# Three-layer graph network with edge attention and typed node update

A Trainium2 kernel in raw Bass, and a series of changes to it. Each change is traced through the code, then its result is given.

The kernel passes messages over 50,000 nodes and 25,000 edges in phases that the engines close with `barrier`, and `pairs` runs each phase's units with two buffer slots, `k` = 0 and 1. SP loads and stores chunks of 1,024 nodes, GpSimd gathers and scatters rows by index, and ScalarE evacuates transposes and applies activations. For every edge tile VectorE writes a one-hot matrix into `onehot[:, s, :]`, and the PE multiplies it with the three parts of `msg`, which accumulates sums per node in `psA[k]`. The MLP rows of a chunk come out in `psR[k]`, from which VectorE adds bias, residual or layer norm into `hout`. Counting semaphores such as `oh_used`, `rows_taken`, `in_st` and `hd_free` hold back each reuse of a slot until its earlier reader has finished.

## The inputs

The reference program's inputs, by name, type and shape:

~~~text
x: float32 [50000, 64]
src: int32 [25000]
dst: int32 [25000]
edge_attr_16: float32 [25000, 16]
edge_attr_32: float32 [25000, 32]
edge_type_3: int32 [25000]
node_type_2: int32 [50000]
L0_gnn_W_in: float32 [64, 64]
L0_gnn_b_in: float32 [64]
L0_gnn_W_edge: float32 [32, 64]
L0_gnn_b_edge: float32 [64]
L0_gnn_mlp_W: float32 [3, 4, 64, 64]
L0_gnn_mlp_b: float32 [3, 4, 64]
L0_gnn_W_out: float32 [64, 64]
L0_gnn_b_out: float32 [64]
L1_gnn_W1: float32 [2, 64, 64]
L1_gnn_b1: float32 [2, 64]
L1_gnn_W2: float32 [2, 64, 64]
L1_gnn_b2: float32 [2, 64]
L1_gnn_W3: float32 [2, 64, 64]
L1_gnn_b3: float32 [2, 64]
L1_gnn_W4: float32 [2, 64, 64]
L1_gnn_b4: float32 [2, 64]
L1_gnn_W5: float32 [3, 16, 64]
L1_gnn_b5: float32 [3, 64]
~~~

## The kernel

This version passes the check below. Parts that the changes do not touch are left out, as marked.

~~~python
from contextlib import ExitStack
import concourse.bass as bass
import concourse.mybir as mybir
fp32 = mybir.dt.float32
bf16 = mybir.dt.bfloat16
fp16 = mybir.dt.float16
i32 = mybir.dt.int32
ALU = mybir.AluOpType
ACT = mybir.ActivationFunctionType
AX = mybir.AxisListType
P = 128
N, E, F = 50000, 25000, 64
ED0, ED1, NT, ET = 32, 16, 2, 3
LAYERS, DEPTH = 3, 4
BUCKET = 512
SUB = BUCKET // P
LOG_BUCKET = BUCKET.bit_length() - 1
NB = -(-N // BUCKET)
NCH = NB // 2
NP = NB * BUCKET
C = 2 * SUB
TE = -(-E // P)
G = 4
NG = TE // G
NBP = NB + 1
LASTP = (N - (NB - 1) * BUCKET) // SUB
ELAST = E - (P - 1) * TE
RS = 2 + ED0
RD = 4 + ED1
XW = 2 * F + 2
ZW = 4 + ET + ET * ED1
EPS = 1e-5
HEAD_DIM = 16.0
assert NCH == NG and NCH % 2 == 1 and TE % G == 0 and NB % 2 == 0 and ELAST > 0
class Chain:
    def __init__(self, eng, sem, per_unit):
        self.eng, self.sem, self.per_unit, self.n, self.base = eng, sem, per_unit, 0, 0
    def start(self, unit):
        self.base, self.n = unit * self.per_unit, 0
    def __call__(self, ins):
        self.n += 1
        ins.then_inc(self.sem, 1)
        self.eng.wait_ge(self.sem, self.base + self.n)
    def end(self):
        assert self.n == self.per_unit, self.n
def pairs(eng, units, body):
    body(0, 0, 0)
    body(1, 1, 0)
    with eng.Fori(1, units // 2) as i:
        for k in range(2):
            body(i * 2 + k, k, i)
    if units % 2:
        body(units - 1, 0, units // 2)
def free(eng, sem, value):
    if not isinstance(value, int) or value > 0:
        eng.wait_ge(sem, value)
def after(k, i):
    return (1, i) if k == 0 else (0, i + 1)
def gnn_program(nc, x, src, dst, ea16, ea32, etype, ntype, W_in, b_in, W_edge, b_edge, mlp_W, mlp_b,
                W_out, b_out, W1, b1, W2, b2, W3, b3, W4, b4, W5, b5, out, stop_at=99):
    ctx = ExitStack()
    with ctx:
        ctx.enter_context(nc.allow_non_contiguous_dma("small parameter vectors laid over partitions"))
        def sb(name, shape, dt=fp32):
            return ctx.enter_context(nc.sbuf_tensor(name, shape, dt))
        def sem(name):
            return ctx.enter_context(nc.semaphore(name))
        recS_d = nc.dram_tensor("recS_d", [P * TE, RS], fp32, kind="Internal")
        recD_d = nc.dram_tensor("recD_d", [P * TE, RD], fp32, kind="Internal")
        h_d = [nc.dram_tensor(f"h{i}_d", [NP, F], fp32, kind="Internal") for i in range(2)]
        xt_d = nc.dram_tensor("xt_d", [NP, XW], fp32, kind="Internal")
# ... lines 72 to 114 left out
        def carve(n):
            cut[0] += n
            assert cut[0] <= NBP * TE
            return arenaA[:, cut[0] - n:cut[0]]
# ... lines 119 to 126 left out
        O = carve(2 * G * 3 * F).rearrange("p (k t w) -> p k t w", k=2, w=3 * F)
# ... lines 128 to 135 left out
        X = sb("X", [P, 2, C * F])
# ... lines 137 to 148 left out
        sq = arenaA[:, tail + TE * ED1:tail + TE * ED1 + C * F]
        assert 2 * C * (XW + F) <= TE * ED1 and tail + TE * ED1 + C * F <= NBP * TE
        onehot = sb("onehot", [P, 2, SUB * P], bf16)
        stat = sb("stat", [P, 8, C])
        mslot = sb("mslot", [P, 2 * C])
        ps = [ctx.enter_context(nc.psum_tensor(f"ps{i}", [P, 512], fp32)) for i in range(8)]
        psA, psT, psM, psR = ps[0:2], ps[2], ps[3:5], ps[5:7]
        psO = ps[3:5]
        def sem2(name):
            return [sem(f"{name}{k}") for k in range(2)]
        phase_done = sem("phase_done")
        cleared, consts, loaded_w, loaded_e, loaded_n = (sem(n) for n in ("cleared", "consts", "loaded_w", "loaded_e", "loaded_n"))
        id_zero, eaD_clear, loaded_ea = sem("id_zero"), sem("eaD_clear"), sem("loaded_ea")
        counts_ready, prefix_ready, sort_step = sem("counts_ready"), sem("prefix_ready"), sem("sort_step")
        NSORT = 32
        def credits(eng):
            for s in range(2):
                eng.sem_inc(oh_used[1][s], 1)
                eng.sem_inc(oh_used[4][s], 1)
        def barrier(eng, n):
            eng.drain().then_inc(phase_done, 1)
            eng.wait_ge(phase_done, 5 * n)
        def chunk_of(t, c, width):
            return t[bass.ds(c * (2 * BUCKET), 2 * BUCKET), :].rearrange("(h p j) f -> p h (j f)", h=2, p=P)
        def halves(t):
            return t.rearrange("p (h w) -> p h w", h=2)
        def wide(t, n=C):
            return t.rearrange("p (j f) -> p j f", j=n)
        def row(v, n=C):
            return v.unsqueeze(1).to_broadcast([P, n, F])
        def earlier(n):
            return (n - 1) * NCH if 1 <= n <= LAYERS else 0
        def used(n, k):
            return (n - 1) * (NCH // 2 + 1 - k) if 1 <= n <= LAYERS else 0
        def sets(make, name):
            a, b, c = make(name + "_in"), make(name + "_gin"), make(name + "_typed")
            return [a, b, b, b, c]
        def one(name):
            s = sem(name)
            return [s] * 4
# ... lines 189 to 201 left out
        rows_ready = sets(sem2, "rows_ready")
        rows_taken = sets(sem2, "rows_taken")
        A_ready = sets(sem2, "sums_ready")
        x_ready, out_ready = sets(sem, "x_ready"), sets(sem, "out_ready")
        oh_ready, oh_used = sets(sem2, "onehot_ready"), sets(sem2, "onehot_used")
        kb_step = sets(sem, "keyb_step")
        ln_step, var_ready, std_ready = ([sem(f"{w}{n}") for n in range(2)] for w in ("ln_step", "var_ready", "std_ready"))
        z_ready, e1_tr, e1_T, e1_mm, e1_O, num_ready, exp_ready = (sem(w) for w in ("z_ready", "e1_tr", "e1_T", "e1_mm", "e1_O", "num_ready", "exp_ready"))
        e1_step, masks_in, alone_waits = sem("e1_step"), sem("masks_in"), sem("alone_waits")
        NW = [0]
        NLN = 7
        block = ctx.enter_context(nc.Block())
        def bounds(eng, n, b):
            tab, l = (tabS, n - 1) if n <= LAYERS else (tabD, 0)
            most = (l + 1) * (TE + NB)
            v = [eng.value_load(tab[0:1, l, bass.ds(b, 1), j:j + 1].rearrange("p b j -> p (b j)"),
                                min_val=0, max_val=[most, most, TE - 1][j]) for j in range(3)]
            return v
        def alone(eng, s, value):
            if not isinstance(value, int):
                eng.wait_ge(s, value)
                eng.sem_inc(alone_waits, 1)
            elif value > 0:
                eng.wait_ge(s, value)
        def tile_of(eng, t0, it0, it, s):
            t = nc.s_assert_within(t0 + (it - it0) * 2 + s, 0, TE,
                                   skip_runtime_bounds_check_because="a bucket's last iteration holds its last tile, or that and the padding tile")
            return eng.snap(t)
        @block.sync
        def _(sp):
            credits(sp)
            sp.wait_ge(cleared, 2)
            def w(out_ap, in_ap):
                sp.dma_start(out_ap, in_ap).then_inc(loaded_w, 16)
                NW[0] += 16
            def edges(out_ap, in_ap, done):
                a = 112
                v = in_ap[0:(P - 1) * TE].rearrange("(p t) -> p t", t=TE) if len(in_ap.shape) == 1 else in_ap[0:(P - 1) * TE, :].rearrange("(p t) f -> p t f", t=TE)
                sp.dma_start(out_ap[0:a], v[0:a]).then_inc(done, 16)
                sp.dma_start(out_ap[a:P - 1], v[a:P - 1]).then_inc(done, 16)
                last = in_ap[(P - 1) * TE:E].unsqueeze(0)
                sp.dma_start(out_ap[P - 1:P, 0:ELAST], last).then_inc(done, 16)
# ... lines 244 to 276 left out
            def load(t, width, dest, done, c, k):
                sp.dma_start(halves(dest), chunk_of(t, c, width)).then_inc(done[k], 16)
            def load_partial(t, dest, done, k):
                first = (NB - 2) * BUCKET
                sp.dma_start(halves(dest)[:, 0, :], t[first:first + BUCKET, :].rearrange("(p j) f -> p (j f)", p=P)).then_inc(done[k], 16)
                sp.dma_start(halves(dest)[0:LASTP, 1, :], t[first + BUCKET:N, :].rearrange("(p j) f -> p (j f)", j=SUB)).then_inc(done[k], 16)
            def loads_and_stores(n, first_load, later_load, store, free):
                first_load(0, 0)
                first_load(1, 1)
                def body(c, k, i):
                    free(c)
                    later_load(c + 2, k)
                    store(c, k)
# ... lines 290 to 296 left out
                for k in range(2):
                    sp.wait_ge(in_st[n][k], 16 * (NCH // 2 + 1 - k + used(n, k)) + (16 if n == 4 and k == 0 else 0))
            def store_h(n, t, width, src_t):
                def store(c, k):
                    sp.wait_ge(out_ready[n], c + 1 + earlier(n))
                    sp.dma_start(chunk_of(t, c, width), halves(src_t[:, k, :])).then_inc(in_st[n][k], 16)
                return store
            def load_x(dest, done):
                def go(c, k):
                    if isinstance(c, int) and c == NCH - 1:
                        load_partial(x, dest[:, k, :], done, k)
                    else:
                        load(x, F, dest[:, k, :], done, c, k)
                return go
# ... lines 311 to 313 left out
            for l in range(LAYERS):
# ... lines 315 to 324 left out
                def load_h(c, k):
                    load(h_d[l % 2], F, hin[:, k, :], in_ld[n], c, k)
                    if last:
                        lx(c, k)
                st = store_h(n, xt_d, XW, xtout) if last else store_h(n, h_d[(l + 1) % 2], F, hout)
                loads_and_stores(n, load_h, load_h, st, lambda c: sp.wait_ge(out_ready[n] if last else x_ready[n], c + 1 + earlier(n)))
                barrier(sp, 4 + 2 * l)
            sp.dma_start(recD, recD_d[:, :].rearrange("(p t) r -> p (t r)", t=TE)).then_inc(rec_back[1], 16)
            sp.wait_ge(rec_back[1], 16)
            barrier(sp, 9)
            def load_t(c, k):
                sp.dma_start(xin[:, k].rearrange("p (h j) w -> p h (j w)", h=2), chunk_of(xt_d, c, XW)).then_inc(in_ld[4][k], 16)
            def store_out(c, k):
                sp.wait_ge(out_ready[4], c + 1)
                if isinstance(c, int) and c == NCH - 1:
                    first = (NB - 2) * BUCKET
                    sp.dma_start(out[first:first + BUCKET, :].rearrange("(p j) f -> p (j f)", p=P), hout[:, k, 0:SUB * F]).then_inc(in_st[4][k], 16)
                    sp.dma_start(out[first + BUCKET:N, :].rearrange("(p j) f -> p (j f)", j=SUB), hout[0:LASTP, k, SUB * F:C * F]).then_inc(in_st[4][k], 16)
                else:
                    sp.dma_start(chunk_of(out, c, F), halves(hout[:, k, :])).then_inc(in_st[4][k], 16)
            loads_and_stores(4, load_t, load_t, store_out, lambda c: sp.wait_ge(out_ready[4], c + 1))
            barrier(sp, 10)
        @block.gpsimd
        def _(gp):
# ... lines 349 to 365 left out
            def scatter(n, dest, width, g, k, i):
                alone(gp, rec_ready[n], (g + 1) * (4 if n == 0 else 6))
                for t in range(G):
                    gp.indirect_dma_start(out=dest[:, :], out_offset=bass.IndirectOffsetOnAxis(ap=islot[:, k, t:t + 1], axis=0),
                                          in_=rslot[:, k, t * width:(t + 1) * width], in_offset=None).then_inc(rec_sent[n][k], 16)
            def all_sent(n):
                for k in range(2):
                    gp.wait_ge(rec_sent[n][k], 16 * G * (NG // 2 + 1 - k))
# ... lines 374 to 376 left out
            for l in range(LAYERS):
# ... lines 378 to 380 left out
                def gather(g, k, i):
                    alone(gp, gathered[l][k], 16 * G * (i + used(l + 1, k)))
                    gp.tensor_copy(islot[:, k, :], gidx[:, bass.ds(g * G, G)]).then_inc(idx_slot[l], 1)
                    gp.wait_ge(idx_slot[l], g + 1 + earlier(l + 1))
                    alone(gp, hd_free[l][k], i + used(l + 1, k))
                    for t in range(G):
                        gp.indirect_dma_start(out=hd[:, k, t * F:(t + 1) * F], out_offset=None, in_=h_d[l % 2][:, :],
                                              in_offset=bass.IndirectOffsetOnAxis(ap=islot[:, k, t:t + 1], axis=0)).then_inc(gathered[l][k], 16)
                pairs(gp, NG, gather)
                barrier(gp, 3 + 2 * l)
                def chunk(c, k, i):
                    if l == 0:
                        scatter(1, recD_d, RD, c, k, i)
                    alone(gp, rows_taken[l + 1][k], i + 1 + used(l + 1, k))
                    gp.tensor_scalar(hout[:, k, :], hout[:, k, :], 0.0, None, ALU.max).then_inc(out_ready[l + 1], 1)
                if l < LAYERS - 1:
                    pairs(gp, NCH, chunk)
# ... lines 398 to 401 left out
            def gather2(g, k, i):
                alone(gp, gathered[3][k], 32 * G * i)
                gp.tensor_copy(islot[:, k, :], gidx[:, bass.ds(g * G, G)]).then_inc(idx_slot[3], 1)
                gp.tensor_copy(islot2[:, k, :], gidx2[:, bass.ds(g * G, G)]).then_inc(idx_slot[3], 1)
                gp.wait_ge(idx_slot[3], 2 * (g + 1))
                alone(gp, hd_free[3][k], i)
                for t in range(G):
                    for dest, sl in ((xs, islot), (xd, islot2)):
                        gp.indirect_dma_start(out=dest[:, k, t, :], out_offset=None, in_=xt_d[:, :],
                                              in_offset=bass.IndirectOffsetOnAxis(ap=sl[:, k, t:t + 1], axis=0)).then_inc(gathered[3][k], 16)
# ... lines 412 to 415 left out
        def _(dve):
            V = nc.vector
# ... lines 418 to 492 left out
            def record(n, g, k, i):
                alone(dve, rec_sent[n][k], 16 * G * i)
                at = bass.ds(g * G, G)
                width = RS if n == 0 else RD
                r = rslot[:, k, 0:G * width].rearrange("p (t r) -> p t r", t=G)
                ri = r.bitcast(i32)
                place = placeS if n == 0 else placeD
                V.tensor_copy(islot[:, k, :], place[:, at]).then_inc(rec_ready[n], 1)
                if n == 0:
                    V.tensor_copy(r[:, :, 0], src_i[:, at]).then_inc(rec_ready[n], 1)
                    V.tensor_scalar(ri[:, :, 1], dst_i[:, at], float(N - 1), None, ALU.min).then_inc(rec_ready[n], 1)
                    V.tensor_copy(r[:, :, 2:RS], eaS[:, at, :]).then_inc(rec_ready[n], 1)
                else:
                    V.tensor_copy(r[:, :, 0], dst_i[:, at]).then_inc(rec_ready[n], 1)
                    V.tensor_scalar(ri[:, :, 1], dst_i[:, at], float(N - 1), None, ALU.min).then_inc(rec_ready[n], 1)
                    V.tensor_scalar(ri[:, :, 2], src_i[:, at], float(N - 1), None, ALU.min).then_inc(rec_ready[n], 1)
                    V.tensor_copy(r[:, :, 3], et_i[:, at]).then_inc(rec_ready[n], 1)
                    V.tensor_copy(r[:, :, 4:RD], eaD[:, at, :]).then_inc(rec_ready[n], 1)
            def project(c, k, i):
                record(0, c, k, i)
                dve.wait_ge(rows_ready[0][k], i + 1)
                free(dve, in_st[0][k], 16 * i)
                V.tensor_tensor(wide(hout[:, k, :]), wide(psR[k][:, :]), row(bin_r[:, :]), ALU.add).then_inc(out_ready[0], 1)
            pairs(dve, NCH, project)
            barrier(dve, 2)
            def onehots(n, half, c):
                b = c * 2 + half
                it0, it1, t0 = bounds(dve, n, b)
                V.tensor_scalar(keyb[:, half, :], key[:, :], bfirst[:, bass.ds(b, 1)], None, ALU.subtract).then_inc(kb_step[n], 1)
                alone(dve, kb_step[n], b + 1 + 2 * earlier(n))
                with dve.Fori(it0, it1) as it:
                    for s in range(2):
                        t = tile_of(dve, t0, it0, it, s)
                        dve.wait_ge(oh_used[n][s], it + 1)
                        V.tensor_scalar(onehot[:, s, :], pat[:, :, :].rearrange("p j q -> p (j q)"), keyb[:, half, bass.ds(t, 1)], None,
                                        ALU.is_equal).then_inc(oh_ready[n][s], 1)
            def norm(chain, n, y, dest):
                y3 = wide(y)
                mean, var, std, rstd = (stat[:, j, :] for j in range(4))
                chain(V.tensor_reduce(out=mean, in_=y3, axis=AX.X, op=ALU.add))
                chain(V.tensor_scalar(mean, mean, 1.0 / F, None, ALU.mult))
                chain(V.tensor_tensor(y3, y3, mean.unsqueeze(2).to_broadcast([P, C, F]), ALU.subtract))
                chain(V.tensor_tensor(sq, y, y, ALU.mult))
                V.tensor_reduce(out=var, in_=wide(sq), axis=AX.X, op=ALU.add).then_inc(var_ready[n], 1)
                dve.wait_ge(std_ready[n], norm.unit + 1)
                chain(V.reciprocal(rstd, std))
                chain(V.tensor_tensor(dest, y3, rstd.unsqueeze(2).to_broadcast([P, C, F]), ALU.mult))
            for l in range(LAYERS):
# ... lines 541 to 545 left out
                def message(g, k, i):
                    at = bass.ds(g * (G * F), G * F)
                    if l == 0:
                        dve.wait_ge(ea_mm, g + 1)
                        V.tensor_tensor(wide(e_all[:, at], G), wide(psR[k][:, 0:G * F], G), row(bedge_r[:, :], G), ALU.add).then_inc(ea_done, 1)
                        dve.wait_ge(ea_done, g + 1)
                    s = X[:, k, C * F // 2:C * F]
                    parts = msg[:, bass.ds(g * (G * 3 * F), G * 3 * F)].rearrange("p (t a f) -> p t a f", a=3, f=F)
                    dve.wait_ge(gathered[l][k], 16 * G * (i + 1 + used(l + 1, k)))
                    V.tensor_tensor(s, hd[:, k, :], e_all[:, at], ALU.add).then_inc(hd_free[l][k], 1)
                    dve.wait_ge(hd_free[l][k], i + 1 + used(l + 1, k))
                    dve.sem_inc(msg_sum[l], 1)
                    dve.wait_ge(msg_hi[l], g + 1 + earlier(l + 1))
                    V.scalar_tensor_tensor(out=wide(s, G), in0=wide(s, G), scalar=0.0, in1=parts[:, :, 0, :], op0=ALU.max, op1=ALU.subtract).then_inc(msg_r1[l], 1)
                    dve.wait_ge(msg_mid[l], g + 1 + earlier(l + 1))
                    V.tensor_tensor(parts[:, :, 2, :], wide(s, G), parts[:, :, 1, :], ALU.subtract)
# ... lines 562 to 566 left out
                if l == 0:
                    V.memset(eaD[96:P, :, :], 0.0).then_inc(eaD_clear, 1)
                    dve.wait_ge(loaded_ea, 48)
                def add_self(c, k, i):
                    dve.wait_ge(A_ready[n][k], i + 1 + used(n, k))
                    dve.wait_ge(in_ld[n][k], 16 * (i + 1 + used(n, k)))
                    V.tensor_tensor(X[:, k, :], psA[k][:, :], hin[:, k, :], ALU.add).then_inc(x_ready[n], 1)
                def finish(c, k, i):
                    dve.wait_ge(rows_ready[n][k], i + 1 + used(n, k))
                    free(dve, in_st[n][k], 16 * (i + used(n, k)))
                    if not last:
                        V.tensor_tensor(wide(hout[:, k, :]), wide(psR[k][:, :]), row(bmlp_r[:, l, :]), ALU.add).then_inc(rows_taken[n][k], 1)
                        return
                    chain.start(c)
                    y = hout[:, k, :]
                    chain(V.tensor_tensor(wide(y), wide(psR[k][:, :]), row(bout_r[:, :]), ALU.add))
                    dve.sem_inc(rows_taken[n][k], 1)
                    part = 16 if isinstance(c, int) and c == NCH - 1 else 0
                    dve.wait_ge(xr_ld[k], 16 * (i + 1) + part)
                    chain(V.tensor_tensor(y, y, xres[:, k, :], ALU.add))
                    norm.unit = c
                    norm(chain, 0, y, wide(y))
                    xt3 = xtout[:, k, :].rearrange("p (j w) -> p j w", w=XW)
                    mc = m[:, bass.ds(c * 2, 2), :, :].rearrange("p b j a -> p (b j) a")
                    for a in range(NT):
                        chain(V.tensor_tensor(xt3[:, :, a * F:(a + 1) * F], wide(y), mc[:, :, a:a + 1].to_broadcast([P, C, F]), ALU.mult))
                    chain(V.tensor_scalar(xt3[:, :, 2 * F:XW], mc, 1.0, None, ALU.mult))
                    chain.end()
                    dve.sem_inc(out_ready[n], 1)
                for h in range(2):
                    onehots(n, h, 0)
                add_self(0, 0, 0)
                def chunk(c, k, i):
                    if l == 0:
                        record(1, c, k, i)
                    for h in range(2):
                        onehots(n, h, c + 1)
                    add_self(c + 1, *after(k, i))
                    finish(c, k, i)
                pairs(dve, NCH - 1, chunk)
                if l == 0:
                    record(1, NG - 1, 0, NG // 2)
                finish(NCH - 1, 0, NCH // 2)
                barrier(dve, 4 + 2 * l)
            dve.wait_ge(rec_back[1], 16)
            V.tensor_copy(key[:, 0:TE], recD3[:, :, 0])
            V.tensor_copy(gidx2[:, :], recD3.bitcast(i32)[:, :, 1]).then_inc(idx_ready[3], 1)
            V.tensor_copy(gidx[:, :], recD3.bitcast(i32)[:, :, 2]).then_inc(idx_ready[3], 1)
            ech = Chain(dve, e1_step, 13)
            def edge_inputs(g, k, i):
                alone(dve, gathered[3][k], 32 * G * (i + 1))
                alone(dve, hd_free[3][k], i)
                V.tensor_copy(z[:, k, :, 0:2], xs[:, k, :, 2 * F:XW]).then_inc(z_ready, 1)
                V.tensor_copy(z[:, k, :, 2:4], xd[:, k, :, 2 * F:XW]).then_inc(z_ready, 1)
                r = recD3[:, bass.ds(g * G, G), :]
                oh = z[:, k, :, 4:4 + ET]
                V.tensor_tensor(oh, r[:, :, 3:4].to_broadcast([P, G, ET]), bid[:, 0:ET].unsqueeze(1).to_broadcast([P, G, ET]), ALU.is_equal).then_inc(z_ready, 1)
                dve.wait_ge(z_ready, g * 4 + 3)
                zz = z[:, k, :, 4 + ET:ZW].rearrange("p t (a f) -> p t a f", a=ET)
                V.tensor_tensor(zz, r[:, :, 4:RD].unsqueeze(2).to_broadcast([P, G, ET, ED1]),
                                oh.unsqueeze(3).to_broadcast([P, G, ET, ED1]), ALU.mult).then_inc(z_ready, 1)
# ... lines 628 to 651 left out
            def edges(g, k, i):
                edge_inputs(g + 1, *after(k, i))
                edge_messages(g, k, i)
            pairs(dve, NG - 1, edges)
            edge_messages(NG - 1, 0, NG // 2)
            barrier(dve, 9)
            chain = Chain(dve, ln_step[1], 9)
            def result(c, k, i):
                chain.start(c)
                dve.wait_ge(A_ready[4][k], i + 1)
                free(dve, in_st[4][k], 16 * i)
                y = hout[:, k, :]
                chain(V.tensor_tensor(wide(y), wide(psA[k][:, :]), xin[:, k, :, 0:F], ALU.add))
                dve.sem_inc(rows_taken[4][k], 1)
                chain(V.tensor_tensor(wide(y), wide(y), xin[:, k, :, F:2 * F], ALU.add))
                norm.unit = c
                norm(chain, 1, y, wide(y))
                chain(V.tensor_copy(stat[:, 6, 0:1], stat[:, 6, 0:1]))
                chain.end()
                dve.sem_inc(out_ready[4], 1)
            for h in range(2):
                onehots(4, h, 0)
            def final(c, k, i):
                for h in range(2):
                    onehots(4, h, c + 1)
                result(c, k, i)
            pairs(dve, NCH - 1, final)
            result(NCH - 1, 0, NCH // 2)
            barrier(dve, 10)
        @block.scalar
        def _(act):
            A = nc.scalar
            barrier(act, 1)
            def project(c, k, i):
                act.wait_ge(pe_stage[0], c + 1)
                free(act, rows_ready[0][k], i)
                A.copy(xT[:, k, :], ps[2 + k][:, :]).then_inc(act_stage[0], 1)
            pairs(act, NCH, project)
            barrier(act, 2)
            for l in range(LAYERS):
                if l == 0:
                    act.wait_ge(rec_back[0], 16)
                def message(g, k, i):
                    if l == 0:
                        slot = X[:, k, 0:G * ED0]
                        A.copy(slot.rearrange("p (t f) -> p t f", t=G), recS3[:, bass.ds(g * G, G), 2:RS]).then_inc(ea_slot, 1)
                        act.wait_ge(ea_tr, g + 1)
                        A.copy(xT[:, k, 0:P], ps[3 + k][:, 0:P]).then_inc(ea_T, 1)
                    parts = msg[:, bass.ds(g * (G * 3 * F), G * 3 * F)].rearrange("p (t a f) -> p t a f", a=3, f=F)
                    s = wide(X[:, k, C * F // 2:C * F], G)
                    act.wait_ge(msg_sum[l], g + 1 + earlier(l + 1))
                    A.activation(parts[:, :, 0, :], s, ACT.Relu).then_inc(msg_hi[l], 1)
                    act.wait_ge(msg_r1[l], g + 1 + earlier(l + 1))
                    A.copy(parts[:, :, 1, :], s).then_inc(msg_mid[l], 1)
                pairs(act, NG, message)
# ... lines 707 to 711 left out
                def chunk(c, k, i):
                    act.wait_ge(pe_stage[n], first + c * stages + 1)
                    A.copy(xT[:, 0, :], psT[:, :]).then_inc(act_stage[n], 1)
                    for j in range(stages - 1):
                        act.wait_ge(pe_stage[n], first + c * stages + 2 + j)
                        A.activation(xT[:, (j + 1) % 2, :], psM[j % 2][:, :], ACT.Relu,
                                     bias=bmlp_c[:, l * DEPTH + j:l * DEPTH + j + 1]).then_inc(act_stage[n], 1)
                    if last:
                        act.wait_ge(var_ready[0], c + 1)
                        A.activation(stat[:, 2, :], stat[:, 1, :], ACT.Sqrt, bias=eps[:, :], scale=1.0 / F).then_inc(std_ready[0], 1)
                pairs(act, NCH, chunk)
                barrier(act, 4 + 2 * l)
            def edges(g, k, i):
                act.wait_ge(e1_tr, g + 1)
                A.copy(xsT, ps[0][:, :]).then_inc(e1_T, 1)
                A.copy(xdT, ps[1][:, :]).then_inc(e1_T, 1)
                A.copy(zT[0:ZW, :], ps[2][0:ZW, :]).then_inc(e1_T, 1)
                act.wait_ge(e1_mm, g + 1)
                for h in range(2):
                    A.copy(O[:, k, 2 * h:2 * h + 2, :], psO[h][:, 0:6 * F].rearrange("p (t w) -> p t w", t=2))
                act.drain().then_inc(e1_O, 1)
                act.wait_ge(num_ready, g + 1)
                A.activation(stat[:, 3, 0:G], stat[:, 2, 0:G], ACT.Exp).then_inc(exp_ready, 1)
            pairs(act, NG, edges)
            barrier(act, 9)
            def typed(c):
                A.copy(mslot[:, :], m[:, bass.ds(c * 2, 2), :, :].rearrange("p b j a -> p (b j a)")).then_inc(masks_in, 1)
                act.wait_ge(pe_stage[4], c + 1)
                A.copy(xmT[:, 0:512], ps[2][:, :]).then_inc(act_stage[4], 1)
                A.copy(xmT[:, 512:1024], ps[3][:, :]).then_inc(act_stage[4], 1)
                A.copy(mT[0:2 * C, :], ps[4][0:2 * C, 0:P]).then_inc(act_stage[4], 1)
            def std(c):
                act.wait_ge(var_ready[1], c + 1)
                A.activation(stat[:, 2, :], stat[:, 1, :], ACT.Sqrt, bias=eps[:, :], scale=1.0 / F).then_inc(std_ready[1], 1)
            typed(0)
            def final(c, k, i):
                typed(c + 1)
                std(c)
# ... lines 750 to 753 left out
        def _(pe):
            T = nc.tensor
# ... lines 756 to 761 left out
            def turn(dest, source):
                for q in range(4):
                    last = T.transpose(dest[:, q * P:(q + 1) * P], source[:, q * P:(q + 1) * P], ident[:, :])
                return last
            def rows(dest, source, weight):
                for q in range(4):
                    last = T.matmul(dest[:, q * P:(q + 1) * P], source[:, q * P:(q + 1) * P], weight, start=True, stop=True)
                return last
            def project(c, k, i):
                part = 16 if isinstance(c, int) and c == NCH - 1 else 0
                pe.wait_ge(in_ld[0][k], 16 * (i + 1) + part)
                turn(ps[2 + k], hin[:, k, :]).then_inc(pe_stage[0], 1)
                pe.wait_ge(act_stage[0], c + 1)
                free(pe, out_ready[0], 2 * i)
                rows(psR[k], xT[:, k, :], Win[:, :]).then_inc(rows_ready[0][k], 1)
            pairs(pe, NCH, project)
            barrier(pe, 2)
            def scattered(n, half, c, k):
                b = c * 2 + half
                it0, it1, t0 = bounds(pe, n, b)
                with pe.Fori(it0, it1) as it:
                    for s in range(2):
                        t = tile_of(pe, t0, it0, it, s) * (3 * F)
                        pe.wait_ge(oh_ready[n][s], it + 1)
                        for j in range(SUB):
                            at = half * SUB * F + j * F
                            for a in range(3):
                                mm = T.matmul(psA[k][:, at:at + F], onehot[:, s, j * P:(j + 1) * P],
                                              msg[:, bass.ds(t + a * F, F)], start=False, stop=False, skip_group_check=True)
                        mm.then_inc(oh_used[n][s], 1)
            def open_sums(k):
                T.matmul(psA[k][:, :], zeros[:, 0:P], zeros[:, :], start=True, stop=False, skip_group_check=True)
            def close_sums(n, k):
                T.matmul(psA[k][:, 0:F], zeros[:, 0:P], zeros[:, 0:F], start=False, stop=True, skip_group_check=True).then_inc(A_ready[n][k], 1)
            for l in range(LAYERS):
                def edge_part(g, k, i):
                    pe.wait_ge(ea_slot, g + 1)
                    T.transpose(ps[3 + k][:, 0:P], X[:, k, 0:G * ED0], ident[:, :]).then_inc(ea_tr, 1)
                    pe.wait_ge(ea_T, g + 1)
                    free(pe, ea_done, 2 * i)
                    T.matmul(psR[k][:, 0:G * F], xT[:, k, 0:P], Wedge[:, :, :].rearrange("p t f -> p (t f)"), start=True, stop=True).then_inc(ea_mm, 1)
                if l == 0:
                    pairs(pe, NG, edge_part)
                barrier(pe, 3 + 2 * l)
                n = l + 1
                last = l == LAYERS - 1
                stages = DEPTH + (1 if last else 0)
                first = l * NCH * DEPTH
                def mlp(c, j):
                    pe.wait_ge(act_stage[n], first + c * stages + 1 + j)
                    T.matmul(psM[j % 2][:, :], Wmlp[:, l * DEPTH + j, :], xT[:, j % 2, :], start=True, stop=True).then_inc(pe_stage[n], 1)
                def chunk(c, k, i, more=True):
# ... lines 814 to 817 left out
                        open_sums(k1)
                        scattered(n, 0, c + 1, k1)
                    mlp(c, 0)
                    if more:
                        scattered(n, 1, c + 1, k1)
                        close_sums(n, k1)
                    for j in range(1, stages - 1):
                        mlp(c, j)
                    pe.wait_ge(act_stage[n], first + c * stages + stages)
                    free(pe, rows_taken[n][k], i + used(n, k))
                    rows(psR[k], xT[:, (stages - 1) % 2, :], Wout[:, :] if last else Wmlp[:, l * DEPTH + DEPTH - 1, :]).then_inc(rows_ready[n][k], 1)
                open_sums(0)
                for h in range(2):
                    scattered(n, h, 0, 0)
                close_sums(n, 0)
                pairs(pe, NCH - 1, chunk)
                chunk(NCH - 1, 0, NCH // 2, more=False)
                barrier(pe, 4 + 2 * l)
            def edges(g, k, i):
# ... lines 837 to 839 left out
                for t in range(G):
                    tr = T.transpose(ps[1][:, t * P:(t + 1) * P], xd[:, k, t, 0:P], ident[:, :])
                tr.then_inc(hd_free[3][k], 1)
                for t in range(G):
                    tr = T.transpose(ps[2][0:ZW, t * P:(t + 1) * P], z[:, k, t, :], ident[:, :])
                tr.then_inc(e1_tr, 1)
                pe.wait_ge(e1_T, 3 * (g + 1))
                for t in range(G):
# ... lines 848 to 854 left out
            barrier(pe, 9)
            def typed(c, k, i):
                pe.wait_ge(in_ld[4][k], 16 * (i + 1))
                for j in range(C):
                    T.transpose(ps[2 + j // 4][:, (j % 4) * P:(j % 4 + 1) * P], xin[:, k, j, 0:P], ident[:, :])
                pe.wait_ge(masks_in, c + 1)
                T.transpose(ps[4][0:2 * C, 0:P], mslot[:, :], ident[:, :]).then_inc(pe_stage[4], 1)
            def final(c, k, i, more=True):
                pe.wait_ge(act_stage[4], 3 * (c + 1))
                free(pe, rows_taken[4][k], i)
                T.matmul(psA[k][:, :], mT[0:2 * C, :], B1[:, :], start=True, stop=False, skip_group_check=True)
                for j in range(C):
                    T.matmul(psA[k][:, j * F:(j + 1) * F], xmT[:, j * P:(j + 1) * P], W1s[:, :], start=False, stop=False, skip_group_check=True)
                for h in range(2):
                    scattered(4, h, c, k)
                close_sums(4, k)
                if more:
                    typed(c + 1, *after(k, i))
            typed(0, 0, 0)
            pairs(pe, NCH - 1, final)
            final(NCH - 1, 0, NCH // 2, more=False)
            barrier(pe, 10)
_INS = ['x', 'src', 'dst', 'edge_attr_16', 'edge_attr_32', 'edge_type_3', 'node_type_2', 'L0_gnn_W_in', 'L0_gnn_b_in',
# ... lines 878 to 880 left out
def kernel(**inputs):
# ... lines 882 to 887 left out
    for name in _INS:
        a = _np.ascontiguousarray(inputs[name])
        arrays[f"in_{name}_dram"] = a
        args.append(nc.dram_tensor(f"in_{name}_dram", a.shape, _mybir.dt.from_np(a.dtype), kind="ExternalInput").ap())
    out = nc.dram_tensor("out_0_dram", (N, F), _mybir.dt.float32, kind="ExternalOutput").ap()
# ... lines 893 to 896 left out
~~~

## The check

Each version is built for the chip and then run in the instruction-level simulator with its race detector on. The run must end, and the outputs must be finite and agree with the reference within bounds. A version can fail by a data race (a PSUM bank conflict among them), a semaphore race, a deadlock, NaN or inf, wrong values, a read of memory that it has not written, or a refusal by the build. The simulator fills memory that was never written with NaN and refuses most reads of bytes that still belong to an earlier tile.

## Change 1, to the kernel above

~~~diff
--- before.py
+++ after.py
@@ -615,7 +615,7 @@
             ech = Chain(dve, e1_step, 13)
             def edge_inputs(g, k, i):
                 alone(dve, gathered[3][k], 32 * G * (i + 1))
-                alone(dve, hd_free[3][k], i)
+                dve.wait_ge(e1_tr, g - 1 if not isinstance(g, int) else max(g - 1, 0))
                 V.tensor_copy(z[:, k, :, 0:2], xs[:, k, :, 2 * F:XW]).then_inc(z_ready, 1)
                 V.tensor_copy(z[:, k, :, 2:4], xd[:, k, :, 2 * F:XW]).then_inc(z_ready, 1)
                 r = recD3[:, bass.ds(g * G, G), :]
@@ -659,7 +659,7 @@
             def result(c, k, i):
                 chain.start(c)
                 dve.wait_ge(A_ready[4][k], i + 1)
-                free(dve, in_st[4][k], 16 * i)
+                dve.wait_ge(in_st[4][k], 16 * i)
                 y = hout[:, k, :]
                 chain(V.tensor_tensor(wide(y), wide(psA[k][:, :]), xin[:, k, :, 0:F], ALU.add))
                 dve.sem_inc(rows_taken[4][k], 1)
~~~

The change makes edge_inputs wait on e1_tr at a count based on g instead of on hd_free[3][k], and makes result wait on in_st[4][k] even when the value is zero. Two things are to be checked: whether e1_tr at g - 1 means that the PE has read z[:, k] of group g - 2, and whether wait_ge on in_st[4][k] passes at zero.

In the PE's `edges` the last transpose that reads `z[:, k, t, :]` carries `tr.then_inc(e1_tr, 1)`, once per group. The TensorE page of the Trainium skill says that matmuls, of which a transpose is one, start and complete in program order. A count of g - 1 therefore covers the `z` transposes of groups 0 to g - 2, and group g - 2 is the last earlier user of slot k. For groups 0 and 1 `max(g - 1, 0)` gives 0; group 2 asks for 1, which group 0 supplies. Between the increment of `hd_free[3][k]` and that of `e1_tr` the PE only issues four transposes and no wait, so no new circle arises. `z[:, k]` is rewritten only after it has been read.

`store_out` adds 16 to `in_st[4][k]` per whole chunk. At i = 0 `result` asks for 0, which a count starting at 0 meets on arrival. For larger i the value is what `free` asked: unit 48 has i = 24 and asks for 384, from the 24 stores of units 0, 2, ..., 46. `hout[:, k, :]` stays protected.

Verdict: it passes the check.

Result: the version passed the check.

## Change 2, to the kernel above

This one passes the check and is taken as given; a later change starts from it.

~~~diff
--- before.py
+++ after.py
@@ -824,7 +824,7 @@
                     for j in range(1, stages - 1):
                         mlp(c, j)
                     pe.wait_ge(act_stage[n], first + c * stages + stages)
-                    free(pe, rows_taken[n][k], i + used(n, k))
+                    pe.wait_ge(rows_taken[n][k], i + used(n, k))
                     rows(psR[k], xT[:, (stages - 1) % 2, :], Wout[:, :] if last else Wmlp[:, l * DEPTH + DEPTH - 1, :]).then_inc(rows_ready[n][k], 1)
                 open_sums(0)
                 for h in range(2):
@@ -861,7 +861,7 @@
                 T.transpose(ps[4][0:2 * C, 0:P], mslot[:, :], ident[:, :]).then_inc(pe_stage[4], 1)
             def final(c, k, i, more=True):
                 pe.wait_ge(act_stage[4], 3 * (c + 1))
-                free(pe, rows_taken[4][k], i)
+                pe.wait_ge(rows_taken[4][k], i)
                 T.matmul(psA[k][:, :], mT[0:2 * C, :], B1[:, :], start=True, stop=False, skip_group_check=True)
                 for j in range(C):
                     T.matmul(psA[k][:, j * F:(j + 1) * F], xmT[:, j * P:(j + 1) * P], W1s[:, :], start=False, stop=False, skip_group_check=True)
~~~

## Change 3, on top of change 2

~~~diff
--- before.py
+++ after.py
@@ -44,16 +44,11 @@
     def end(self):
         assert self.n == self.per_unit, self.n
 def pairs(eng, units, body):
-    body(0, 0, 0)
-    body(1, 1, 0)
-    with eng.Fori(1, units // 2) as i:
+    with eng.Fori(0, units // 2) as i:
         for k in range(2):
             body(i * 2 + k, k, i)
     if units % 2:
         body(units - 1, 0, units // 2)
-def free(eng, sem, value):
-    if not isinstance(value, int) or value > 0:
-        eng.wait_ge(sem, value)
 def after(k, i):
     return (1, i) if k == 0 else (0, i + 1)
 def gnn_program(nc, x, src, dst, ea16, ea32, etype, ntype, W_in, b_in, W_edge, b_edge, mlp_W, mlp_b,
@@ -161,10 +156,6 @@
         id_zero, eaD_clear, loaded_ea = sem("id_zero"), sem("eaD_clear"), sem("loaded_ea")
         counts_ready, prefix_ready, sort_step = sem("counts_ready"), sem("prefix_ready"), sem("sort_step")
         NSORT = 32
-        def credits(eng):
-            for s in range(2):
-                eng.sem_inc(oh_used[1][s], 1)
-                eng.sem_inc(oh_used[4][s], 1)
         def barrier(eng, n):
             eng.drain().then_inc(phase_done, 1)
             eng.wait_ge(phase_done, 5 * n)
@@ -218,18 +209,14 @@
                                 min_val=0, max_val=[most, most, TE - 1][j]) for j in range(3)]
             return v
         def alone(eng, s, value):
-            if not isinstance(value, int):
-                eng.wait_ge(s, value)
-                eng.sem_inc(alone_waits, 1)
-            elif value > 0:
-                eng.wait_ge(s, value)
+            eng.wait_ge(s, value)
+            eng.sem_inc(alone_waits, 1)
         def tile_of(eng, t0, it0, it, s):
             t = nc.s_assert_within(t0 + (it - it0) * 2 + s, 0, TE,
                                    skip_runtime_bounds_check_because="a bucket's last iteration holds its last tile, or that and the padding tile")
             return eng.snap(t)
         @block.sync
         def _(sp):
-            credits(sp)
             sp.wait_ge(cleared, 2)
             def w(out_ap, in_ap):
                 sp.dma_start(out_ap, in_ap).then_inc(loaded_w, 16)
@@ -511,7 +498,7 @@
             def project(c, k, i):
                 record(0, c, k, i)
                 dve.wait_ge(rows_ready[0][k], i + 1)
-                free(dve, in_st[0][k], 16 * i)
+                dve.wait_ge(in_st[0][k], 16 * i)
                 V.tensor_tensor(wide(hout[:, k, :]), wide(psR[k][:, :]), row(bin_r[:, :]), ALU.add).then_inc(out_ready[0], 1)
             pairs(dve, NCH, project)
             barrier(dve, 2)
@@ -523,7 +510,7 @@
                 with dve.Fori(it0, it1) as it:
                     for s in range(2):
                         t = tile_of(dve, t0, it0, it, s)
-                        dve.wait_ge(oh_used[n][s], it + 1)
+                        dve.wait_ge(oh_used[n][s], it)
                         V.tensor_scalar(onehot[:, s, :], pat[:, :, :].rearrange("p j q -> p (j q)"), keyb[:, half, bass.ds(t, 1)], None,
                                         ALU.is_equal).then_inc(oh_ready[n][s], 1)
             def norm(chain, n, y, dest):
@@ -573,7 +560,7 @@
                     V.tensor_tensor(X[:, k, :], psA[k][:, :], hin[:, k, :], ALU.add).then_inc(x_ready[n], 1)
                 def finish(c, k, i):
                     dve.wait_ge(rows_ready[n][k], i + 1 + used(n, k))
-                    free(dve, in_st[n][k], 16 * (i + used(n, k)))
+                    dve.wait_ge(in_st[n][k], 16 * (i + used(n, k)))
                     if not last:
                         V.tensor_tensor(wide(hout[:, k, :]), wide(psR[k][:, :]), row(bmlp_r[:, l, :]), ALU.add).then_inc(rows_taken[n][k], 1)
                         return
@@ -581,7 +568,7 @@
                     y = hout[:, k, :]
                     chain(V.tensor_tensor(wide(y), wide(psR[k][:, :]), row(bout_r[:, :]), ALU.add))
                     dve.sem_inc(rows_taken[n][k], 1)
-                    part = 16 if isinstance(c, int) and c == NCH - 1 else 0
+                    part = 16 if isinstance(c, int) else 0
                     dve.wait_ge(xr_ld[k], 16 * (i + 1) + part)
                     chain(V.tensor_tensor(y, y, xres[:, k, :], ALU.add))
                     norm.unit = c
@@ -615,7 +602,7 @@
             ech = Chain(dve, e1_step, 13)
             def edge_inputs(g, k, i):
                 alone(dve, gathered[3][k], 32 * G * (i + 1))
-                alone(dve, hd_free[3][k], i)
+                dve.wait_ge(e1_tr, g - 1 if not isinstance(g, int) else max(g - 1, 0))
                 V.tensor_copy(z[:, k, :, 0:2], xs[:, k, :, 2 * F:XW]).then_inc(z_ready, 1)
                 V.tensor_copy(z[:, k, :, 2:4], xd[:, k, :, 2 * F:XW]).then_inc(z_ready, 1)
                 r = recD3[:, bass.ds(g * G, G), :]
@@ -659,7 +646,7 @@
             def result(c, k, i):
                 chain.start(c)
                 dve.wait_ge(A_ready[4][k], i + 1)
-                free(dve, in_st[4][k], 16 * i)
+                dve.wait_ge(in_st[4][k], 16 * i)
                 y = hout[:, k, :]
                 chain(V.tensor_tensor(wide(y), wide(psA[k][:, :]), xin[:, k, :, 0:F], ALU.add))
                 dve.sem_inc(rows_taken[4][k], 1)
@@ -684,7 +671,7 @@
             barrier(act, 1)
             def project(c, k, i):
                 act.wait_ge(pe_stage[0], c + 1)
-                free(act, rows_ready[0][k], i)
+                act.wait_ge(rows_ready[0][k], i)
                 A.copy(xT[:, k, :], ps[2 + k][:, :]).then_inc(act_stage[0], 1)
             pairs(act, NCH, project)
             barrier(act, 2)
@@ -768,11 +755,11 @@
                     last = T.matmul(dest[:, q * P:(q + 1) * P], source[:, q * P:(q + 1) * P], weight, start=True, stop=True)
                 return last
             def project(c, k, i):
-                part = 16 if isinstance(c, int) and c == NCH - 1 else 0
+                part = 16 if isinstance(c, int) else 0
                 pe.wait_ge(in_ld[0][k], 16 * (i + 1) + part)
                 turn(ps[2 + k], hin[:, k, :]).then_inc(pe_stage[0], 1)
                 pe.wait_ge(act_stage[0], c + 1)
-                free(pe, out_ready[0], 2 * i)
+                pe.wait_ge(out_ready[0], 2 * i)
                 rows(psR[k], xT[:, k, :], Win[:, :]).then_inc(rows_ready[0][k], 1)
             pairs(pe, NCH, project)
             barrier(pe, 2)
@@ -798,7 +785,7 @@
                     pe.wait_ge(ea_slot, g + 1)
                     T.transpose(ps[3 + k][:, 0:P], X[:, k, 0:G * ED0], ident[:, :]).then_inc(ea_tr, 1)
                     pe.wait_ge(ea_T, g + 1)
-                    free(pe, ea_done, 2 * i)
+                    pe.wait_ge(ea_done, 2 * i)
                     T.matmul(psR[k][:, 0:G * F], xT[:, k, 0:P], Wedge[:, :, :].rearrange("p t f -> p (t f)"), start=True, stop=True).then_inc(ea_mm, 1)
                 if l == 0:
                     pairs(pe, NG, edge_part)
~~~

The change starts the pairs loop at unit 0, removes free and credits, makes their guarded waits plain, waits for oh_used at it, and moves edge_inputs to e1_tr. Two things are to be checked: whether oh_used[n][s] reaching it means that the PE has read what onehot[:, s, :] held, and whether part adds 16 for unit NCH - 1 alone.

In `scattered` twelve matmuls, SUB = 4 times three parts, read `onehot[:, s, j * P:(j + 1) * P]`, and the last carries `mm.then_inc(oh_used[n][s], 1)`. Matmuls complete in program order by the Trainium skill's TensorE page, so one increment stands for all twelve reads. With `credits(sp)` gone, the count is the number of iterations the PE has finished in slot s. The wait for `it` thus covers iterations 0 to it - 1, the last of which filled the slot. The version it starts from required finished + 1 >= it + 1, which is the same condition.

`pairs` now hands `body` a Python integer only in `body(units - 1, 0, units // 2)`. The PE's `project` has 49 units, so that integer is 48 = NCH - 1. `finish` receives one only from `finish(NCH - 1, 0, NCH // 2)`, since 48 units leave no tail. `load_partial` issues two DMAs, so slot 0 receives 24 * 16 + 32 = 416, equal to 16 * 25 + 16. Of the remaining plain waits, those whose value is 0 at i = 0 are met on arrival, and the others, such as `in_st[n][k]` in layers 2 and 3, keep their values. The call in `edges` passes g + 1 to `edge_inputs`, so the wait on `e1_tr` asks for 0 in group 1 and is not negative later; at g - 1 it covers the `z` transposes of groups 0 to g - 2.

Verdict: it passes the check.

Result: the version passed the check.

## Change 4, to the kernel above

~~~diff
--- before.py
+++ after.py
@@ -44,9 +44,7 @@
     def end(self):
         assert self.n == self.per_unit, self.n
 def pairs(eng, units, body):
-    body(0, 0, 0)
-    body(1, 1, 0)
-    with eng.Fori(1, units // 2) as i:
+    with eng.Fori(0, units // 2) as i:
         for k in range(2):
             body(i * 2 + k, k, i)
     if units % 2:
~~~

The change removes the two peeled calls of body in pairs and starts its Fori at 0, so that units 0 and 1 run inside the loop. Two things are to be checked: whether waits whose register value is zero in the first iteration pass at once, and whether tests such as isinstance(c, int) and c == NCH - 1 still select the right units.

In the first iteration i is a register holding 0. `free` and `alone` test `isinstance(value, int)`, so they now issue waits such as `in_st[0][k]` for 16 * 0, `rows_ready[0][k]` for 0 and `out_ready[0]` for 2 * 0. A count never lies below 0, so each is met on arrival, where the peeled calls issued none. Waits that were positive keep their values: `after(1, 0)` is (0, 1), so unit 1's `edge_inputs` still asks `hd_free[3][0]` for 1. `credits(sp)` and the wait for `it + 1` both stay, so the count on `oh_used` still balances.

With 49 units the loop runs i = 0 to 23 and covers units 0 to 47, and `body(units - 1, 0, units // 2)` passes the integer 48. With 48 units the loop covers all of them, and calls such as `finish(NCH - 1, 0, NCH // 2)` follow. `c == NCH - 1` holds only for the integer 48; units 0 and 1 took the false side as integers and take it as register expressions. The extra 16 in `part` still goes to unit 48 alone, which `load_partial` fills with two DMAs.

Verdict: it passes the check.

Result: the version passed the check.
